# A change to a kernel

A Trainium2 kernel in Tile for eight cores. Each change is traced through the code before it is run; then its result is given, and at the end why.

## The inputs

From the reference program:

~~~python
kernel_name = 'mk_adj_preln_d4_adj_r2_0491ed'
~~~

The reference program's inputs, by name, type and shape, before any split over the cores:

~~~text
x: bfloat16 [64, 128, 128]
adj: bfloat16 [64, 128, 128]
L0_gnn_W: bfloat16 [128, 128]
L0_gnn_b: bfloat16 [128]
L1_gnn_W1: bfloat16 [128, 64]
L1_gnn_b1: bfloat16 [128]
L1_gnn_W2: bfloat16 [128, 128]
L1_gnn_b2: bfloat16 [128]
L1_gnn_Wa: bfloat16 [128, 128]
L1_gnn_Wd1: bfloat16 [128, 128]
L1_gnn_bd1: bfloat16 [128]
L1_gnn_Wd2: bfloat16 [128, 128]
L1_gnn_bd2: bfloat16 [128]
L2_gnn_W1: bfloat16 [128, 128]
L2_gnn_b1: bfloat16 [128]
L2_gnn_W2: bfloat16 [128, 128]
L2_gnn_b2: bfloat16 [128]
L2_gnn_W_ih: bfloat16 [384, 128]
L2_gnn_W_hh: bfloat16 [384, 128]
L2_gnn_b_ih: bfloat16 [384]
L2_gnn_b_hh: bfloat16 [384]
L3_gnn_W: bfloat16 [256, 128]
L3_gnn_b: bfloat16 [128]
~~~

## The kernel

This version passes the check below.

~~~python
import math
import numpy as np
import concourse.bass as bass
import concourse.tile as tile
from concourse import mybir
BF = mybir.dt.bfloat16
F32 = mybir.dt.float32
ALU = mybir.AluOpType
ACTF = mybir.ActivationFunctionType
AX = mybir.AxisListType
G = 8
HG = 4
N = 128
CAPS = [128] * 6 + [122, 112, 98, 82, 64, 48, 36, 26, 18, 18, 8, 8] + [4] * 8
OFFS = [sum(CAPS[:k]) for k in range(len(CAPS) + 1)]
S = OFFS[-1]
CH = [(0, 4), (4, 8), (8, len(CAPS))]
LN2 = math.log(2.0)
def input_shard_spec():
    sh = (("core_a", "core_b", "hbm"), None, None)
    return {"x": sh, "adj": sh}
def runs_of_equal_caps(k0, k1):
    k = k0
    while k < k1:
        e = k
        while e < k1 and CAPS[e] == CAPS[k]:
            e += 1
        yield k, e
        k = e
def kernel(tc, ins, outs):
    nc = tc.nc
    out = outs[0]
    from contextlib import ExitStack
    with tc.block(schedule_with_timeline_sim=True), ExitStack() as es:
        cp = es.enter_context(tc.sbuf_pool(name="const", bufs=1))
        sp = es.enter_context(tc.sbuf_pool(name="main", bufs=1))
        wp = es.enter_context(tc.sbuf_pool(name="work", bufs=2))
        wl = es.enter_context(tc.sbuf_pool(name="loop", bufs=3))
        pc = es.enter_context(tc.psum_pool(name="pc", bufs=1))
        cur = [0]
        def view(t, shape):
            flat = t[:, 0, :] if len(t.shape) == 3 else t[:, :]
            n = int(np.prod(shape[1:]))
            names = " ".join("abc"[:len(shape) - 1])
            return flat[0:shape[0], 0:n].rearrange(f"p ({names}) -> p {names}", **{"abc"[i]: shape[i + 1] for i in range(len(shape) - 1)}) \
                if len(shape) > 2 else flat[0:shape[0], 0:n]
        def wide(dt=F32):
            return pc.tile([N, 2, 512] if dt is F32 else [N, 2, 1024], dt, tag="W", name="pcw", bufs=3)
        def psum(shape, dt=F32, w=False):
            if w or cur[0] == "W":
                return view(wide(dt), shape)
            return view(pc.tile([N, 512] if dt is F32 else [N, 1024], dt, tag=f"c{cur[0]}", name="pcc"), shape)
        def short(n=HG):
            return wp.tile([N, HG, N], BF, tag="short", name="short", bufs=20)[:, 0:n, :]
        last, free_tables = [], []
        def table(ins):
            if last and not free_tables:
                tc.add_manual_dep(ins.ins, last[-1].ins.name,
                                  mybir.DependencyInfo(mybir.DependencyClass.NoSync, mybir.DependencyReason.DATA), reason="table order")
            last.append(ins)
        V, A, P, T = nc.vector, nc.scalar, nc.gpsimd, nc.tensor
        an = [sp.tile([N, HG, N], BF, name=f"an{h}") for h in range(2)]
        xn = [sp.tile([N, HG, N], BF, name=f"xn{h}") for h in range(2)]
        for h in range(2):
            nc.sync.dma_start(out=an[h][:], in_=ins["adj"][h * HG:(h + 1) * HG].rearrange("b i j -> i b j"))
        for h in range(2):
            nc.scalar.dma_start(out=xn[h][:], in_=ins["x"][h * HG:(h + 1) * HG].rearrange("b i j -> i b j"))
        wn = cp.tile([N, 13, N], BF, name="wn")
        w0 = cp.tile([N, N], BF, name="w0")
        br = cp.tile([14, N], BF, name="br")
        w3 = cp.tile([N, 2, N], BF, name="w3")
        def load_bias(nm, row, r):
            nc.gpsimd.dma_start(out=br[row:row + r, :], in_=ins[nm][:].rearrange("(a f) -> a f", a=r))
        iof = cp.tile([N, N], F32, name="iof")
        iop = cp.tile([N, 1], F32, name="iop")
        nc.gpsimd.iota(iof[:], pattern=[[1, N]], base=0, channel_multiplier=0, allow_small_or_imprecise_dtypes=True)
        nc.gpsimd.iota(iop[:], pattern=[[0, 1]], base=0, channel_multiplier=1, allow_small_or_imprecise_dtypes=True)
        nc.sync.dma_start(out=wn[:, 0, 0:64], in_=ins["L1_gnn_W1"][:])
        nc.sync.dma_start(out=wn[:, 1, :], in_=ins["L1_gnn_W2"][:])
        nc.sync.dma_start(out=w0[:], in_=ins["L0_gnn_W"][:])
        for k, nm in enumerate(("L0_gnn_b", "L1_gnn_b1", "L1_gnn_b2", "L1_gnn_bd1", "L1_gnn_bd2", "L2_gnn_b1", "L2_gnn_b2")):
            load_bias(nm, k, 1)
        load_bias("L2_gnn_b_ih", 7, 3)
        load_bias("L2_gnn_b_hh", 10, 3)
        load_bias("L3_gnn_b", 13, 1)
        for k, nm in enumerate(("L1_gnn_Wa", "L1_gnn_Wd1", "L1_gnn_Wd2", "L2_gnn_W1", "L2_gnn_W2")):
            nc.sync.dma_start(out=wn[:, 2 + k, :], in_=ins[nm][:])
        nc.sync.dma_start(out=wn[:, 7:10, :], in_=ins["L2_gnn_W_ih"][:].rearrange("(a o) h -> o a h", a=3))
        nc.sync.dma_start(out=wn[:, 10:13, :], in_=ins["L2_gnn_W_hh"][:].rearrange("(a o) h -> o a h", a=3))
        nc.sync.dma_start(out=w3[:], in_=ins["L3_gnn_W"][:].rearrange("(a d) o -> d a o", a=2))
        ident = cp.tile([N, N], BF, name="ident")
        upper = cp.tile([N, N], BF, name="upper")
        ones = cp.tile([N, N], BF, name="ones")
        iob = cp.tile([N, N], BF, name="iob")
        tie = cp.tile([1, HG, N], BF, name="tie")
        tiec = cp.tile([N, 1], F32, name="tiec")
        db = cp.tile([N, 1], F32, name="db")
        mh = cp.tile([N, G], F32, name="mh")
        def constants():
            V.memset(ones[:], 1.0)
            V.memset(mh[:], -0.5)
            V.tensor_copy(out=iob[:], in_=iof[:])
            V.tensor_scalar(out=ident[:], in0=iob[:], scalar1=iop[:], scalar2=None, op0=ALU.is_equal)
            V.tensor_scalar(out=upper[:], in0=iob[:], scalar1=iop[:], scalar2=None, op0=ALU.is_ge)
            for b in range(HG):
                V.tensor_scalar(out=tie[0:1, b, :], in0=iof[0:1, :], scalar1=-1.0 / 256, scalar2=None, op0=ALU.mult)
            V.tensor_scalar(out=tiec[:], in0=iop[:], scalar1=-1.0 / 256, scalar2=None, op0=ALU.mult)
            V.tensor_scalar(out=db[0:64], in0=iop[0:64], scalar1=-math.sqrt(0.5), scalar2=None, op0=ALU.mult)
            V.tensor_scalar(out=db[64:128], in0=iop[64:128], scalar1=64.0, scalar2=-math.sqrt(0.5), op0=ALU.subtract, op1=ALU.mult)
        at, perm, permT, dn, oh, ohe, oha = [], [], [], [], [], [], []
        dks, rks = [], []
        def structure(h):
            w = h == 0
            mn = wp.tile([N, HG, N], BF, name="mn")
            dk = sp.tile([N, HG], F32, name=f"dk{h}")
            dks.append(dk)
            for b in range(HG):
                V.tensor_scalar(out=mn[:, b, :], in0=an[h][:, b, :], scalar1=0.0, scalar2=None, op0=ALU.not_equal, op1=ALU.add,
                                accum_out=dk[:, b:b + 1])
            key = wp.tile([N, HG], F32, name="key")
            V.tensor_scalar(out=key[:], in0=dk[:], scalar1=tiec[:], scalar2=None, op0=ALU.add)
            dkb = wp.tile([N, HG], BF, name="dkb")
            V.tensor_copy(out=dkb[:], in_=dk[:])
            dg = wp.tile([N, HG], F32, name="dg")
            junka = wp.tile([N, N], BF, name="junka")
            for b in range(HG):
                A.activation(out=junka[:], in_=an[h][:, b, :], func=ACTF.Copy, accum_out=dg[:, b:b + 1])
            yield
            pk = psum([N, HG, N], F32, w)
            for b in range(HG):
                T.matmul(pk[:, b, :], lhsT=dkb[:, b:b + 1].broadcast_to([N, N]), rhs=ident[:], start=True, stop=False)
                T.matmul(pk[:, b, :], lhsT=ones[0:1, :], rhs=tie[:, b, :], start=False, stop=True)
            rk = sp.tile([N, HG], F32, name=f"rk{h}")
            rks.append(rk)
            junk = wp.tile([N, N], BF, name="junk")
            pm = sp.tile([N, HG, N], BF, name=f"pm{h}")
            for b in range(HG):
                V.tensor_scalar(out=junk[:], in0=pk[:, b, :], scalar1=key[:, b:b + 1], scalar2=None, op0=ALU.is_gt,
                                op1=ALU.add, accum_out=rk[:, b:b + 1])
                V.tensor_scalar(out=pm[:, b, :], in0=iob[:], scalar1=rk[:, b:b + 1], scalar2=None, op0=ALU.is_equal)
            perm.append(pm)
            dge = wp.tile([N, HG], F32, name="dge")
            P.tensor_scalar(out=dge[:], in0=dg[:], scalar1=1e-8, scalar2=None, op0=ALU.add)
            d = sp.tile([N, HG], F32, name=f"dn{h}")
            P.tensor_tensor(out=d[:], in0=dge[:], in1=mh[:, 0:HG], op=ALU.pow)
            dn.append(d)
            yield
            p2 = psum([N, HG, N], F32, w)
            for b in range(HG):
                T.matmul(p2[:, b, :], lhsT=an[h][:, b, :], rhs=pm[:, b, :], start=True, stop=True)
            ap = wp.tile([N, HG, N], BF, name="ap")
            A.copy(out=ap[:], in_=p2[:])
            ap2 = wp.tile([N, HG, N], BF, name="ap2")
            A.activation(out=ap2[:], in_=p2[:], func=ACTF.Square)
            mp = wp.tile([N, HG, N], BF, name="mp")
            V.tensor_scalar(out=mp[:], in0=ap[:], scalar1=0.0, scalar2=None, op0=ALU.not_equal)
            yield
            pr = psum([N, HG, N], F32, w)
            T.matmul(pr[:], lhsT=upper[:], rhs=mp[:], start=True, stop=True)
            rm = wp.tile([N, HG, N], BF, name="rm")
            V.tensor_tensor(out=rm[:], in0=pr[:], in1=mp[:], op=ALU.mult)
            yield
            o = sp.tile([N, HG, S], BF, name=f"oh{h}")
            oe = sp.tile([N, HG, S], BF, name=f"oe{h}")
            oa = sp.tile([N, HG, S], BF, name=f"oa{h}")
            oh.append(o)
            ohe.append(oe)
            oha.append(oa)
            def times(fac, dst, eng, ka, kb, b0, b1):
                for k0, k1 in runs_of_equal_caps(ka, kb):
                    c, n = CAPS[k0], k1 - k0
                    eng.tensor_tensor(
                        out=dst[:, b0:b1, OFFS[k0]:OFFS[k1]].rearrange("p b (n c) -> p b n c", n=n),
                        in0=o[:, b0:b1, OFFS[k0]:OFFS[k1]].rearrange("p b (n c) -> p b n c", n=n),
                        in1=fac[:, b0:b1, 0:c].unsqueeze(2).broadcast_to([N, b1 - b0, n, c]), op=ALU.mult)
            for k0, k1 in CH:
                for k in range(k0, k1):
                    c = CAPS[k]
                    V.tensor_scalar(out=o[:, :, OFFS[k]:OFFS[k] + c], in0=rm[:, :, 0:c], scalar1=float(k + 1), scalar2=None,
                                    op0=ALU.is_equal)
                times(ap, oe, V, k0, k1, 0, HG)
                yield
                if h == 0 and k0 < CH[2][0]:
                    times(ap2, oa, P, k0, k1, 0, HG)
            p3 = psum([N, HG, N], BF, w)
            for b in range(HG):
                T.transpose(p3[:, b, :], pm[:, b, :], ident[:])
            t = sp.tile([N, HG, N], BF, name=f"pmT{h}")
            A.copy(out=t[:], in_=p3[:])
            permT.append(t)
            yield
            p1 = psum([N, HG, N], BF)
            for b in range(HG):
                T.transpose(p1[:, b, :], an[h][:, b, :], ident[:])
            t = sp.tile([N, HG, N], BF, name=f"at{h}")
            A.copy(out=t[:], in_=p1[:])
            at.append(t)
            yield
            def late():
                for k0, k1 in CH if h else CH[2:]:
                    times(ap2, oa, P, k0, k1, 0, HG)
                    yield
            squares[h] = late
        squares = {}
        def later(h):
            yield from squares[h]()
        wt = cp.tile([N, 13, N], BF, name="wt")
        bc = cp.tile([N, 14], F32, name="bc")
        rs2 = cp.tile([N, 1], F32, name="rs2")
        b2f = cp.tile([N, 1], F32, name="b2f")
        brz = cp.tile([N, 2], F32, name="brz")
        w3c = cp.tile([N, 2, N], BF, name="w3c")
        def weights_first():
            V.tensor_copy(out=wn[:, 0, 64:128], in_=wn[:, 0, 0:64])
            pw = psum([N, 2, N], BF)
            for k in range(2):
                T.transpose(pw[:, k, :], wn[:, k, :], ident[:])
            A.copy(out=wt[:, 0:2, :], in_=pw)
            pb = psum([N, 14], BF)
            T.transpose(pb, br[:], ident[0:14, 0:14])
            V.tensor_copy(out=bc[:], in_=pb)
            V.reduce_sum(out=rs2[:], in_=wn[:, 1, :], axis=AX.X)
            V.tensor_scalar(out=b2f[:], in0=rs2[:], scalar1=-LN2, scalar2=bc[:, 2:3], op0=ALU.mult, op1=ALU.add)
        def weights_rest():
            for k0, k1 in ((2, 7), (7, 13)):
                pw = psum([N, k1 - k0, N], BF)
                for k in range(k0, k1):
                    T.transpose(pw[:, k - k0, :], wn[:, k, :], ident[:])
                A.copy(out=wt[:, k0:k1, :], in_=pw)
            P.tensor_tensor(out=brz[:], in0=bc[:, 7:9], in1=bc[:, 10:12], op=ALU.add)
            P.tensor_tensor(out=w3c[:, 0, :], in0=w3[:, 0, :], in1=w3[:, 1, :], op=ALU.subtract)
            P.tensor_copy(out=w3c[:, 1, :], in_=w3[:, 1, :])
        def sel(k):
            return ident[0:14, k:k + 1].broadcast_to([14, N])
        def bias(out, k, n=HG, start=True):
            T.matmul(out, lhsT=sel(k), rhs=br[:, :].unsqueeze(1).broadcast_to([14, n, N]), start=start, stop=False)
        def stats(src, n):
            st = wp.tile([N, HG, 6], F32, name="st", bufs=4)
            mv = wp.tile([N, HG, 2], F32, name="mv", bufs=4)
            for b in range(n):
                V.bn_stats(out=st[:, b, :], in_=src[:, b, :])
            for b in range(n):
                V.bn_aggr(out=mv[:, b, :], in_=st[:, b, :])
            ve = wp.tile([N, HG], F32, name="ve", bufs=4)
            P.tensor_scalar(out=ve[:, 0:n], in0=mv[:, 0:n, 1], scalar1=1e-5, scalar2=None, op0=ALU.add)
            rs = wp.tile([N, HG], F32, name="rs", bufs=4)
            P.tensor_tensor(out=rs[:, 0:n], in0=ve[:, 0:n], in1=mh[:, 0:n], op=ALU.pow)
            return mv, rs
        def norm(src, n=HG):
            mv, rs = stats(src, n)
            y = short(n)
            for b in range(n):
                V.tensor_scalar(out=y[:, b, :], in0=src[:, b, :], scalar1=mv[:, b, 0:1], scalar2=rs[:, b:b + 1],
                                op0=ALU.subtract, op1=ALU.mult)
            return y
        def to_T(src, n=HG, keep=False):
            p = psum([N, n, N], BF)
            for b in range(n):
                T.transpose(p[:, b, :], src[:, b, :], ident[:])
            t = wp.tile([N, HG, N], BF, name="h2T", bufs=3)[:, 0:n, :] if keep else short(n)
            A.activation(out=t, in_=p[:], func=ACTF.Relu)
            return t
        x1 = []
        def layer0(h):
            dd = short()
            for b in range(HG):
                A.activation(out=dd[:, b, :], in_=ident[:], func=ACTF.Copy, scale=dn[h][:, b:b + 1])
            p = psum([N, HG, N])
            for b in range(HG):
                T.matmul(p[:, b, :], lhsT=an[h][:, b, :], rhs=dd[:, b, :], start=True, stop=True)
            ats = short()
            A.copy(out=ats, in_=p[:])
            yield
            mv, rs = stats(xn[h], HG)
            r2 = wp.tile([N, HG], F32, name="r2")
            P.tensor_tensor(out=r2[:], in0=rs[:], in1=dn[h][:], op=ALU.mult)
            r3 = wp.tile([N, HG], F32, name="r3")
            P.tensor_tensor(out=r3[:], in0=mv[:, :, 0], in1=r2[:], op=ALU.mult)
            nb = wp.tile([N, HG], F32, name="nb")
            P.tensor_scalar(out=nb[:], in0=r3[:], scalar1=-1.0, scalar2=None, op0=ALU.mult)
            hd = short()
            for b in range(HG):
                A.activation(out=hd[:, b, :], in_=xn[h][:, b, :], func=ACTF.Relu, scale=r2[:, b:b + 1], bias=nb[:, b:b + 1])
            yield
            p = psum([N, HG, N])
            for b in range(HG):
                T.matmul(p[:, b, :], lhsT=hd[:, b, :], rhs=ats[:, b, :], start=True, stop=True)
            sT = short()
            A.copy(out=sT, in_=p[:])
            yield
            po = psum([N, HG, N])
            T.matmul(po[:], lhsT=ident[:], rhs=xn[h][:], start=True, stop=False)
            bias(po[:], 0, start=False)
            for b in range(HG):
                T.matmul(po[:, b, :], lhsT=sT[:, b, :], rhs=w0[:], start=False, stop=(b == HG - 1))
            t = sp.tile([N, HG, N], BF, name=f"x1{h}")
            A.copy(out=t[:], in_=po[:])
            x1.append(t)
            yield
        gs = []
        def basis(h):
            for q in range(2):
                g = sp.tile([N, S], BF, name=f"g{h}{q}")
                pk = wp.tile([N, S], BF, name="packed")
                for part in (CH[0:2], CH[2:3]):
                    pe = wide()
                    s0 = OFFS[part[0][0]]
                    for ci, (k0, k1) in enumerate(part):
                        lo, hi = OFFS[k0], OFFS[k1]
                        for u in range(2):
                            T.matmul(pe[64 * u:64 * u + 64, ci, 0:hi - lo], lhsT=ones[:, 0:64], rhs=ohe[h][:, 2 * q + u, lo:hi],
                                     start=True, stop=True)
                    e0 = OFFS[part[-1][1]]
                    flat = pe[:].rearrange("p a c -> p (a c)")[:, 0:e0 - s0]
                    table(A.activation(out=g[:, s0:e0], in_=flat, func=ACTF.Derivative_Erf, bias=db[:], scale=math.sqrt(0.5) * 63.0 / 5.0))
                    if h == 0:
                        A.copy(out=pk[:, s0:e0], in_=flat)
                    else:
                        V.tensor_copy(out=pk[:, s0:e0], in_=flat)
                    yield
                for u in range(2):
                    for v in range(2):
                        nc.sync.dma_start(out=ohe[h][64 * v:64 * v + 64, 2 * q + u, :], in_=pk[64 * u:64 * u + 64, :])
                gs.append(g)
        rfs = []
        def layer1_pre(h):
            y = norm(x1[h])
            yield
            h1T = to_T(y)
            yield
            p = psum([N, HG, N])
            for b in range(HG):
                T.matmul(p[:, b, :], lhsT=h1T[:, b, :], rhs=wt[:, 2, :], start=True, stop=True)
            rf = short()
            A.copy(out=rf[:], in_=p[:])
            rfs.append(rf)
            yield
        def layer1(h):
            rf = rfs[h]
            acc = psum([N, HG, N])
            items = [(q, k0, k1) for q in range(2) for k0, k1 in CH]
            hs, msgs = {}, {}
            for i in range(len(items) + 2):
                if i < len(items):
                    q, k0, k1 = items[i]
                    lo, hi = OFFS[k0], OFFS[k1]
                    w = hi - lo
                    g = gs[2 * h + q]
                    p1 = wide()
                    for u in range(2):
                        T.matmul(p1[:, u, 0:w], lhsT=wt[64 * u:64 * u + 64, 0, :], rhs=g[64 * u:64 * u + 64, lo:hi], start=True, stop=True)
                    hh = wl.tile([N, 2, 512], BF, name="hh")
                    table(A.activation(out=hh[:, :, 0:w], in_=p1[:, :, 0:w], func=ACTF.Softplus, bias=bc[:, 1:2], scale=math.sqrt(math.pi) / 2))
                    p3 = wide()
                    for u in range(2):
                        T.matmul(p3[:, u, 0:w], lhsT=rf[:, 2 * q + u, :], rhs=oha[h][:, 2 * q + u, lo:hi], start=True, stop=True)
                    gg = wl.tile([N, 2, 512], BF, name="gg")
                    if i % 2 == 1:
                        V.tensor_copy(out=gg[:, :, 0:w], in_=p3[:, :, 0:w])
                    else:
                        A.copy(out=gg[:, :, 0:w], in_=p3[:, :, 0:w])
                    hs[i] = (hh, gg)
                if 1 <= i <= len(items):
                    q, k0, k1 = items[i - 1]
                    w = OFFS[k1] - OFFS[k0]
                    hh, gg = hs.pop(i - 1)
                    p2 = wide()
                    for u in range(2):
                        T.matmul(p2[:, u, 0:w], lhsT=wt[:, 1, :], rhs=hh[:, u, 0:w], start=True, stop=True)
                    msg = wl.tile([N, 2, 512], BF, name="msg")
                    V.scalar_tensor_tensor(out=msg[:, :, 0:w], in0=p2[:, :, 0:w], scalar=b2f[:], in1=gg[:, :, 0:w], op0=ALU.add, op1=ALU.mult)
                    msgs[i - 1] = msg
                if i >= 2:
                    q, k0, k1 = items[i - 2]
                    msg = msgs.pop(i - 2)
                    for k in range(k0, k1):
                        c, a = CAPS[k], OFFS[k] - OFFS[k0]
                        T.matmul(acc[:, 2 * q:2 * q + 2, 0:c], lhsT=wt[:, 3, :], rhs=msg[:, :, a:a + c], start=(k == 0),
                                 stop=(k == len(CAPS) - 1))
                    if k1 == len(CAPS):
                        zf = wp.tile([N, 2, N], F32, tag="wide", name="zf", bufs=4)
                        table(A.activation(out=zf[:], in_=acc[:, 2 * q:2 * q + 2, :], func=ACTF.Softplus, bias=bc[:, 3:4], scale=1.0))
                        zT = short(2)
                        V.tensor_scalar(out=zT, in0=zf[:], scalar1=-LN2, scalar2=None, op0=ALU.add)
                        zs[h, q] = zT
                yield
        zs = {}
        x2 = [sp.tile([N, HG, N], BF, name=f"x2{h}") for h in range(2)]
        def layer1_post(h, b0, b1):
            n = b1 - b0
            p = psum([N, n, N])
            for b in range(b0, b1):
                T.matmul(p[:, b - b0, :], lhsT=zs[h, b // 2][:, b % 2, :], rhs=wt[:, 4, :], start=True, stop=True)
            y2 = short(n)
            A.copy(out=y2, in_=p[:])
            yield
            p = psum([N, n, N])
            bias(p[:], 4, n)
            for b in range(n):
                T.matmul(p[:, b, :], lhsT=permT[h][:, b0 + b, :], rhs=y2[:, b, :], start=False, stop=(b == n - 1))
            V.tensor_tensor(out=x2[h][:, b0:b1, :], in0=p[:], in1=x1[h][:, b0:b1, :], op=ALU.add)
            yield
        x3 = [sp.tile([N, HG, N], BF, name=f"x3{h}") for h in range(2)]
        mid = {}
        def layer2a(h, b0, b1):
            n = b1 - b0
            y = norm(x2[h][:, b0:b1, :], n)
            yield
            hT = to_T(y, n, True)
            yield
            p = psum([N, n, N])
            T.matmul(p[:], lhsT=wt[:, 5, :], rhs=hT, start=True, stop=True)
            m1 = short(n)
            A.activation(out=m1, in_=p[:], func=ACTF.Relu, bias=bc[:, 5:6], scale=1.0)
            yield
            p = psum([N, n, N])
            bias(p[:], 6, n)
            for b in range(n):
                T.matmul(p[:, b, :], lhsT=m1[:, b, :], rhs=wt[:, 6, :], start=False, stop=(b == n - 1))
            m2 = short(n)
            V.tensor_scalar(out=m2, in0=p[:], scalar1=0.0, scalar2=None, op0=ALU.max)
            yield
            p = psum([N, n, N])
            for b in range(n):
                T.matmul(p[:, b, :], lhsT=m2[:, b, :], rhs=at[h][:, b0 + b, :], start=True, stop=True)
            mg = wp.tile([N, HG, N], BF, name="mg", bufs=3)[:, 0:n, :]
            V.tensor_scalar(out=mg, in0=p[:], scalar1=0.0, scalar2=None, op0=ALU.max)
            for a in range(b0, b1, 2):
                mid[h, a] = hT[:, a - b0:a - b0 + 2, :], mg[:, a - b0:a - b0 + 2, :]
            yield
        def layer2b(h, b0, b1):
            n = b1 - b0
            hT, mg = mid[h, b0]
            w = psum([N, 2, 2, N])
            T.matmul(w[:, 0], lhsT=wt[:, 10, :], rhs=hT, start=True, stop=False)
            T.matmul(w[:, 0], lhsT=wt[:, 7, :], rhs=mg, start=False, stop=True)
            T.matmul(w[:, 1], lhsT=wt[:, 11, :], rhs=hT, start=True, stop=False)
            T.matmul(w[:, 1], lhsT=wt[:, 8, :], rhs=mg, start=False, stop=True)
            r = short(n)
            table(A.activation(out=r, in_=w[:, 0], func=ACTF.Sigmoid, bias=brz[:, 0:1], scale=1.0))
            z = short(n)
            table(A.activation(out=z, in_=w[:, 1], func=ACTF.Sigmoid, bias=brz[:, 1:2], scale=1.0))
            yield
            w = psum([N, 2, 2, N])
            T.matmul(w[:, 0], lhsT=wt[:, 12, :], rhs=hT, start=True, stop=True)
            T.matmul(w[:, 1], lhsT=wt[:, 9, :], rhs=mg, start=True, stop=False)
            t1 = short(n)
            V.scalar_tensor_tensor(out=t1, in0=w[:, 0], scalar=bc[:, 12:13], in1=r, op0=ALU.add, op1=ALU.mult)
            T.matmul(w[:, 1], lhsT=ident[:], rhs=t1, start=False, stop=True)
            nn = short(n)
            table(A.activation(out=nn, in_=w[:, 1], func=ACTF.Tanh, bias=bc[:, 9:10], scale=1.0))
            yield
            d = short(n)
            V.tensor_tensor(out=d, in0=hT, in1=nn, op=ALU.subtract)
            d2 = short(n)
            V.tensor_tensor(out=d2, in0=d, in1=z, op=ALU.mult)
            p = psum([N, n, N])
            for b in range(n):
                T.matmul(p[:, b, :], lhsT=nn[:, b, :], rhs=ident[:], start=(b == 0), stop=False)
            for b in range(n):
                T.matmul(p[:, b, :], lhsT=d2[:, b, :], rhs=ident[:], start=False, stop=(b == n - 1))
            V.tensor_tensor(out=x3[h][:, b0:b1, :], in0=p[:], in1=x2[h][:, b0:b1, :], op=ALU.add)
            yield
        pqs, mine, every = {}, {}, {}
        def layer3_pre(h, b0, b1):
            y = norm(x3[h][:, b0:b1, :], 2)
            yield
            hT = to_T(y, 2)
            yield
            pq = wp.tile([N, 2, 2, N], BF, name="pq", bufs=3)
            p = psum([N, 2, 2, N])
            bias(p[:, :, 0, :], 13, 2)
            for u in range(2):
                for a in range(2):
                    T.matmul(p[:, u, a, :], lhsT=hT[:, u, :], rhs=w3c[:, a, :], start=False, stop=(u == 1 and a == 1))
            A.copy(out=pq[:], in_=p[:])
            pqs[h, b0] = pq
            yield
        def layer3(h, b0, b1):
            pq = pqs[h, b0]
            vv = oha[h][:, b0:b1, :]
            for ci, (k0, k1) in enumerate(CH):
                lo, hi = OFFS[k0], OFFS[k1]
                w = hi - lo
                p1 = wide()
                for u in range(2):
                    T.matmul(p1[:, u, 0:w], lhsT=pq[:, u, 1, :], rhs=oh[h][:, b0 + u, lo:hi], start=True, stop=False)
                    for ka, kb in runs_of_equal_caps(k0, k1):
                        c, n = CAPS[ka], kb - ka
                        mm = T.matmul(p1[:, u, OFFS[ka] - lo:OFFS[kb] - lo], lhsT=pq[:, u, 0, :],
                                 rhs=perm[h][:, b0 + u, 0:c].unsqueeze(1).broadcast_to([N, n, c]), start=False, stop=(kb == k1))
                rl = wl.tile([N, 2, 512], BF, name="rl")
                A.activation(out=rl[:, :, 0:w], in_=p1[:, :, 0:w], func=ACTF.Relu)
                eng = P if ci == 1 and b0 == 0 else V
                eng.tensor_tensor(out=vv[:, :, lo:hi], in0=ohe[h][:, b0:b1, lo:hi], in1=rl[:, :, 0:w], op=ALU.mult)
                yield
            pes[h, b0] = mm
            yield
        pes = {}
        def folds(h, b0, b1):
            vv = oha[h][:, b0:b1, :]
            def slot(k, n=1):
                return vv[:, :, OFFS[k]:OFFS[k] + n * CAPS[k]]
            def fold(a, b):
                V.tensor_tensor(out=a, in0=a, in1=b, op=ALU.max)
            fold(slot(0, 2), slot(2, 2))
            fold(slot(18, 4), slot(22, 4))
            fold(slot(12)[:, :, 0:CAPS[13]], slot(13))
            fold(slot(10)[:, :, 0:CAPS[11]], slot(11))
            fold(slot(8)[:, :, 0:CAPS[9]], slot(9))
            fold(slot(18, 2), slot(20, 2))
            fold(slot(14), slot(15))
            fold(slot(16), slot(17))
            fold(slot(8)[:, :, 0:CAPS[10]], slot(10))
            fold(slot(12)[:, :, 0:CAPS[14]], slot(14))
            fold(slot(18), slot(19))
            fold(slot(0, 2), slot(4, 2))
            fold(slot(16)[:, :, 0:CAPS[18]], slot(18))
            fold(slot(8)[:, :, 0:CAPS[12]], slot(12))
            fold(slot(6)[:, :, 0:CAPS[7]], slot(7))
            fold(slot(0), slot(1))
            fold(slot(8)[:, :, 0:CAPS[16]], slot(16))
            fold(slot(0)[:, :, 0:CAPS[6]], slot(6))
            fold(slot(0)[:, :, 0:CAPS[8]], slot(8))
            yield
        def close(h, b0, b1, after=None):
            vv = oha[h][:, b0:b1, :]
            pt = psum([N, 2, N], BF)
            for u in range(2):
                t = T.transpose(pt[:, u, :], vv[:, u, 0:N], ident[:])
                if after in pes:
                    tc.add_manual_dep(t.ins, pes[after].ins.name,
                                      mybir.DependencyInfo(mybir.DependencyClass.NoSync, mybir.DependencyReason.DATA), reason="PE order")
            mr = short(2)
            A.activation(out=mr, in_=pt[:], func=ACTF.Relu)
            yield
            finish(h, b0, mr, [permT[h][:, b0 + u, :] for u in range(2)])
            yield
        def finish(h, b0, mr, order):
            p = psum([N, 2, N])
            for u in range(2):
                for e in range(2):
                    T.matmul(p[64 * u:64 * u + 64, e, :], lhsT=ident[:, e:N:2], rhs=x3[h][:, b0 + u, :], start=(e == 0), stop=False)
            for u in range(2):
                for e in range(2):
                    T.matmul(p[64 * u:64 * u + 64, e, :], lhsT=order[u][:, e:N:2], rhs=mr[:, u, :], start=False, stop=(e == 1))
            t = sp.tile([N, 2 * N], BF, name=f"mine{h}{b0}")
            V.tensor_copy(out=t[:], in_=p[:].rearrange("p e f -> p (e f)"))
            mine[h, b0] = t
        def send(h, b0, b1):
            ev = sp.tile([N, 8, 2 * N], BF, name=f"every{h}{b0}")
            with tc.collective(replica_groups=[list(range(8))], shared_outs=[ev[:]], sems=1) as cc:
                (recv,) = cc.sems
                cc.remote_dma_broadcast_einops(ev[:], mine[h, b0][:], remote_sem=recv, repeat="R p f -> S p R f")
                cc.wait_inc(recv, 16, acquire=[ev[:]])
            ov = out.rearrange("(r h q u) (p e) f -> h q u p r (e f)", r=8, h=2, q=2, u=2, e=2)
            for u in range(2):
                eng = nc.sync if u == 0 or h == 0 else nc.scalar
                eng.dma_start(out=ov[h, b0 // 2, u], in_=ev[64 * u:64 * u + 64])
            yield
        short_of_slots = []
        def flag():
            caps = cp.tile([N, len(CAPS)], F32, name="caps")
            for k, e in runs_of_equal_caps(0, len(CAPS)):
                P.memset(caps[:, k:e], float(CAPS[k]))
            over = cp.tile([N, 2, HG], BF, name="over")
            for h in range(2):
                has = wp.tile([N, HG, len(CAPS)], F32, name="has")
                V.tensor_tensor(out=has[:], in0=caps[:].unsqueeze(1).broadcast_to([N, HG, len(CAPS)]),
                                in1=rks[h][:].unsqueeze(2).broadcast_to([N, HG, len(CAPS)]), op=ALU.is_gt)
                cnt = wp.tile([N, HG], F32, name="cnt")
                V.reduce_sum(out=cnt[:], in_=has[:], axis=AX.X)
                V.tensor_tensor(out=over[:, h, :], in0=dks[h][:], in1=cnt[:], op=ALU.is_gt)
            p = psum([16, G])
            T.matmul(p, lhsT=ones[:, 0:16], rhs=over[:].rearrange("p h b -> p (h b)"), start=True, stop=True)
            own = cp.tile([16, G], BF, name="own")
            V.tensor_copy(out=own[:], in_=p)
            each = cp.tile([16, 8, G], BF, name="each")
            with tc.collective(replica_groups=[list(range(8))], shared_outs=[each[:]], sems=1) as cc:
                (recv,) = cc.sems
                cc.remote_dma_broadcast_einops(each[:], own[:], remote_sem=recv, repeat="R p f -> S p R f")
                cc.wait_inc(recv, 16, acquire=[each[:]])
            anyf = cp.tile([1, 1], F32, name="anyf")
            V.reduce_max(out=anyf[:], in_=each[0:1].rearrange("p r f -> p (r f)"), axis=AX.X)
            anyi = cp.tile([1, 1], mybir.dt.int32, name="anyi")
            V.tensor_copy(out=anyi[:], in_=anyf[:])
            short_of_slots.append(nc.values_load(anyi[:], min_val=0, max_val=N))
        def dense():
            with tc.If(short_of_slots[0] > 0), tc.sbuf_pool(name="dense", bufs=1) as dp:
                free_tables.append(True)
                cur[0] = 0
                def run(stage, *where):
                    for _ in stage(*where):
                        pass
                def rows(h, b, i):
                    pa = psum([N, 4, N])
                    for e in range(4):
                        T.matmul(pa[:, e, :], lhsT=ident[:, bass.ds(i + e, 1)].broadcast_to([N, N]), rhs=an[h][:, b, :], start=True, stop=True)
                    return pa
                def dense_layer1(h, b, h1T):
                    p = psum([N, N])
                    T.matmul(p, lhsT=wt[:, 2, :], rhs=h1T[:, b, :], start=True, stop=True)
                    rfT = dp.tile([N, N], F32, name="rfT")
                    V.tensor_copy(out=rfT[:], in_=p)
                    ys = dp.tile([N, N], F32, name="ys")
                    with tc.For_i(0, N, 4) as i:
                        pa = rows(h, b, i)
                        g = wp.tile([N, 4, N], BF, tag="short", name="dgauss", bufs=20)[0:64]
                        A.activation(out=g, in_=pa[0:64], func=ACTF.Derivative_Erf, bias=db[0:64], scale=math.sqrt(0.5) * 63.0 / 5.0)
                        sq = wl.tile([N, 4, N], F32, tag="hh", name="dsq")
                        A.activation(out=sq[:], in_=pa, func=ACTF.Square)
                        p1 = view(wide(), [N, 4, N])
                        T.matmul(p1, lhsT=wt[0:64, 0, :], rhs=g, start=True, stop=True)
                        hh = short()
                        A.activation(out=hh[:], in_=p1, func=ACTF.Softplus, bias=bc[:, 1:2], scale=math.sqrt(math.pi) / 2)
                        p2 = view(wide(), [N, 4, N])
                        T.matmul(p2, lhsT=wt[:, 1, :], rhs=hh[:], start=True, stop=True)
                        ms = wl.tile([N, 4, N], F32, tag="msg", name="dms")
                        V.scalar_tensor_tensor(out=ms[:], in0=p2, scalar=b2f[:], in1=sq[:], op0=ALU.add, op1=ALU.mult)
                        mr = wl.tile([N, 4, N], F32, tag="gg", name="dmr")
                        V.tensor_tensor(out=mr[:], in0=ms[:], in1=rfT[:].unsqueeze(1).broadcast_to([N, 4, N]), op=ALU.mult)
                        V.reduce_sum(out=ys[:, bass.ds(i, 4)], in_=mr[:], axis=AX.X)
                    yb = dp.tile([N, N], BF, name="yb")
                    V.tensor_copy(out=yb[:], in_=ys[:])
                    p = psum([N, N])
                    T.matmul(p, lhsT=wt[:, 3, :], rhs=yb[:], start=True, stop=True)
                    zf = dp.tile([N, N], F32, name="dzf")
                    A.activation(out=zf[:], in_=p, func=ACTF.Softplus, bias=bc[:, 3:4], scale=1.0)
                    zT = dp.tile([N, N], BF, name="dzT")
                    V.tensor_scalar(out=zT[:], in0=zf[:], scalar1=-LN2, scalar2=None, op0=ALU.add)
                    p = psum([N, 1, N])
                    bias(p, 4, 1)
                    T.matmul(p[:, 0, :], lhsT=zT[:], rhs=wt[:, 4, :], start=False, stop=True)
                    V.tensor_tensor(out=x2[h][:, b, :], in0=p[:, 0, :], in1=x1[h][:, b, :], op=ALU.add)
                def dense_layer3(h, b0):
                    pq = pqs[h, b0]
                    mx = dp.tile([N, 2, N], F32, name="mx")
                    for u in range(2):
                        with tc.For_i(0, N, 4) as i:
                            pa = rows(h, b0 + u, i)
                            p1 = view(wide(), [N, 4, N])
                            T.matmul(p1, lhsT=pq[:, u, 1, :], rhs=ident[:].unsqueeze(1).broadcast_to([N, 4, N]), start=True, stop=False)
                            T.matmul(p1, lhsT=pq[:, u, 0, :], rhs=ident[:, bass.ds(i, 4)].unsqueeze(2).broadcast_to([N, 4, N]), start=False, stop=True)
                            rl = wl.tile([N, 4, N], F32, tag="rl", name="drl")
                            A.activation(out=rl[:], in_=p1, func=ACTF.Relu)
                            pr = wl.tile([N, 4, N], F32, tag="msg", name="dpr")
                            V.tensor_tensor(out=pr[:], in0=rl[:], in1=pa, op=ALU.mult)
                            V.reduce_max(out=mx[:, u, bass.ds(i, 4)], in_=pr[:], axis=AX.X)
                    mb = dp.tile([N, 2, N], BF, name="mb")
                    V.tensor_copy(out=mb[:], in_=mx[:])
                    pt = psum([N, 2, N], BF)
                    for u in range(2):
                        T.transpose(pt[:, u, :], mb[:, u, :], ident[:])
                    mr = short(2)
                    A.copy(out=mr, in_=pt)
                    finish(h, b0, mr, [ident[:], ident[:]])
                for h in range(2):
                    h1T = to_T(norm(x1[h]), HG, True)
                    for b in range(HG):
                        dense_layer1(h, b, h1T)
                    run(layer2a, h, 0, HG)
                    for b0 in (0, 2):
                        run(layer2b, h, b0, b0 + 2)
                        run(layer3_pre, h, b0, b0 + 2)
                        dense_layer3(h, b0)
                        run(send, h, b0, b0 + 2)
        def chain(bank, *stages):
            for stage, *where in stages:
                for _ in stage(*where):
                    yield bank
        def wait(n):
            for _ in range(n):
                yield
        def call(f):
            f()
            yield
        def weave(*gens):
            live = [(c, chain(c, *st)) for c, *st in gens]
            while live:
                for item in list(live):
                    cur[0] = item[0]
                    if next(item[1], None) is None:
                        live.remove(item)
        lo, hi, al = (0, 2), (2, 4), (0, 4)
        E = mybir.EngineType
        with tc.manual_schedule(engines={E.DVE, E.Pool}):
            constants()
            weave((0, (structure, 0)))
        with tc.manual_schedule(engines={E.Pool}):
            weave((0, (call, weights_first), (basis, 0), (layer0, 0), (call, weights_rest), (layer1_pre, 0), (later, 0)))
            weave((1, (structure, 1), (basis, 1)))
            flag()
        with tc.manual_schedule(engines={E.Pool}):
            weave((0, (layer1, 0)), (1, (layer0, 1), (layer1_pre, 1)), (1, (later, 1)))
        weave((1, (layer1, 1)), (0, (layer1_post, 0, *al), (layer2a, 0, *al)), ("W", (wait, 6), (layer1_post, 1, *lo), (layer2a, 1, *lo)))
        with tc.manual_schedule(engines={E.PE}):
            weave((1, (layer1_post, 1, *hi), (layer2a, 1, *hi), (layer2b, 1, *hi), (layer3_pre, 1, *hi)), (0, (layer2b, 0, *lo), (layer3_pre, 0, *lo)),
                  ("W", (layer2b, 0, *hi), (layer3_pre, 0, *hi)), ("W", (layer2b, 1, *lo), (layer3_pre, 1, *lo)))
            weave(("W", (layer3, 0, *lo), (folds, 0, *lo)), ("W", (layer3, 0, *hi), (folds, 0, *hi)))
            weave((0, (layer3, 1, *lo), (folds, 1, *lo)), (1, (close, 0, *lo, (1, 0)), (send, 0, *lo), (close, 0, *hi, (1, 0)), (send, 0, *hi)))
            weave(("W", (layer3, 1, *hi), (folds, 1, *hi), (close, 1, *hi), (send, 1, *hi)), (0, (wait, 3), (close, 1, *lo, (1, 2)), (send, 1, *lo)))
        dense()
~~~

## The check

Each version is built for the chip and then run in the instruction-level simulator with its race detector on. The run must end, and the outputs must be finite and agree with the reference within bounds. A version can fail by a data race, a semaphore race, a deadlock, NaN or inf, wrong values, a read of memory that it has not written, or a refusal by the build. The simulator fills memory that was never written with NaN and refuses most reads of bytes that still belong to an earlier tile. Tile gives a tile its slot at its first write; tiles of one tag take their slots in the order in which the code first writes them, while other ready work may be reordered; a deadlock over slots is found when the kernel is built.

## Change 1, to the kernel above

~~~diff
--- before.py
+++ after.py
@@ -693,7 +693,7 @@
         with tc.manual_schedule(engines={E.Pool}):
             weave((0, (layer1, 0)), (1, (layer0, 1), (layer1_pre, 1)), (1, (later, 1)))
         weave((1, (layer1, 1)), (0, (layer1_post, 0, *al), (layer2a, 0, *al)), ("W", (wait, 6), (layer1_post, 1, *lo), (layer2a, 1, *lo)))
-        with tc.manual_schedule(engines={E.PE}):
+        with tc.manual_schedule(engines={E.DVE}):
             weave((1, (layer1_post, 1, *hi), (layer2a, 1, *hi), (layer2b, 1, *hi), (layer3_pre, 1, *hi)), (0, (layer2b, 0, *lo), (layer3_pre, 0, *lo)),
                   ("W", (layer2b, 0, *hi), (layer3_pre, 0, *hi)), ("W", (layer2b, 1, *lo), (layer3_pre, 1, *lo)))
             weave(("W", (layer3, 0, *lo), (folds, 0, *lo)), ("W", (layer3, 0, *hi), (folds, 0, *hi)))
~~~

### Trace

1. The diff has one hunk. The second-to-last schedule context goes from `tc.manual_schedule(engines={E.PE})` to `engines={E.DVE}`. It covers four `weave` calls: the tail of half 1, `layer2b`, `layer3_pre`, `layer3`, `folds`, `close`, `send`. No tile, shape, tag, semaphore or index changes. TensorE order becomes the scheduler's choice, and VectorE is held to code order. Affected tags include `W` (3), `c0`, `c1`, `short` (20), `rl` (3), `pq` (3), `h2T` (3), `mg` (3).

2. Is the argument legal? `constants()` already runs under `engines={E.DVE, E.Pool}`, so the name and the set form exist. `E.PE` is simply no longer used. This closes.

3. Can VectorE in code order wait for something later in the code? Data edges point backward, so only slots can point forward. PSUM first: `layer2b` writes `w`, reads it in two Sigmoids, then yields. `layer3` writes `p1`, reads it in the Relu, then yields. Each PSUM tile dies inside its own segment, so a later tile on `c0`, `c1` or `W` waits only on earlier code.

4. `short`: a `layer2b` chain carries `r` and `z` across one yield, then `z` and `nn`; `layer3_pre` carries `y`, then `hT`. Four chains holding two or three each, plus `zs[1, 1]`, stay below 20. `h2T` and `mg` are each written by three calls here: (0, al), (1, lo), (1, hi). That is exactly three slots.

5. `pq` is different: four `layer3_pre` calls, three slots. Chain lengths in the first weave are 2+5+3+3 = 13 rounds for (1, hi) and 3+3 = 6 for the others. (0, lo), (0, hi) and (1, lo) take slots in round 6. In round 13 `A.copy(out=pq[:], in_=p[:])` for (1, hi) needs a slot whose readers are in `layer3`, later in the code. This is a forward edge.

6. Does that edge close a cycle? The copy is on ScalarE, which neither version fixes. It waits for `layer3(0, lo)` or `layer3(0, hi)` matmuls. Those need `W` tiles, the Relu into `rl`, and the multiply on VectorE or GpSimd. Earlier VectorE work includes (1, hi)'s `norm`, which reads `x3`, not `pq`. The blocked copy holds only a `c1` tile, and the next `c1` user is `close(0, lo)` in the third weave. `layer3` calls `wide()` whatever `cur[0]` is. No path returns, so there is no cycle.

7. Third weave on VectorE: chunk multiplies of `layer3(1, lo)` alternate with `V.tensor_copy(out=t[:], in_=p[:]...)` from `finish`. In round 1 `after in pes` is false for (0, lo). For (0, hi), in round 4, chain 0 has just set `pes[1, 0]`, so the manual edge points to an earlier matmul whose `rl` multiply is also earlier in VectorE order. In the last weave (1, 2) is set in round 4 before `close(1, lo)`, which waited 3. These edges stay acyclic.

8. Free TensorE order: could PSUM groups mix? `layer2b` opens `w[:, 0]` and `w[:, 1]` in one bank, both with `start=True`. The Trainium skill (PSUM) states that a second start clears the whole bank's bits over the quadrants, so `w[:, 1]` starting between the two `w[:, 0]` matmuls would lose the `hT` term. `hT` is ready before `mg`, so readiness alone would allow it. Dependencies, however, are kept at bank level: same-bank TensorE pairs keep queue order, which the listed tracking supplies for one tensor. That keeps the four matmuls in code order.

9. The same question holds for `start=(b == 0)` in `layer2b`, `start=(e == 0)` in `finish`, and the bias in `layer3_pre`: later columns rely on the first matmul's clear. The first write takes the slot and same-bank order follows. `finish` puts `u` in different quadrants, whose bits are separate. Column tiles may share a bank; both use all 128 rows, so no row-tile conflict arises.

10. Data races: semaphores are derived from the final order. A VectorE read of `w[:, 0]` against a TensorE write to `w[:, 1]` is a cross-engine pair in one bank and is serialised. `send` keeps its `wait_inc(recv, 16, ...)`, and `t` is the only source its broadcast reads. No semaphore arithmetic moves.

11. The forecast is a pass. The riskiest access is the interleaved start in `w[:, 1]` under free TensorE order, closed by bank-level ordering. Second is the fourth `pq`, which closes because `layer3` takes `wide()` and not `c1`. Remaining doubt is how strictly the scheduler keeps same-bank order, and slot deadlock.

Verdict before the run: it passes the check (chance of passing: 79 in 100).

### Result

The version passed the check.

## Why change 1 passed

A near version deadlocked:

~~~text
concourse.bass_interp.DeadlockException: Deadlock detected!
Tile pcw_1447 (needed by I-1448, InstMatmult from kernel.py::487) is waiting for a slot of tag 'W' of pool 'pc' (bufs=3); all of that tag's slots are held by pcw_1419, pcw_1427, pcw_1435.
Tile pq_1411 (needed by I-1418, InstTensorCopy from kernel.py::476) is waiting for a slot of tag 'pq' (without tag= or offset=, a tile's tag is its name) of pool 'work' (bufs=3); all of that tag's slots are held by pq_1337, pq_1345, pq_1353.
If the tiles on a line above must be live at the same time, raise bufs= for their tag or give some of them another tag.
[cut]
~~~

From that version to this one:

~~~diff
--- before.py
+++ after.py
@@ -694,5 +694,5 @@
             weave((0, (layer1, 0)), (1, (layer0, 1), (layer1_pre, 1)), (1, (later, 1)))
         weave((1, (layer1, 1)), (0, (layer1_post, 0, *al), (layer2a, 0, *al)), ("W", (wait, 6), (layer1_post, 1, *lo), (layer2a, 1, *lo)))
-        with tc.manual_schedule(engines={E.Activation}):
+        with tc.manual_schedule(engines={E.DVE}):
             weave((1, (layer1_post, 1, *hi), (layer2a, 1, *hi), (layer2b, 1, *hi), (layer3_pre, 1, *hi)), (0, (layer2b, 0, *lo), (layer3_pre, 0, *lo)),
                   ("W", (layer2b, 0, *hi), (layer3_pre, 0, *hi)), ("W", (layer2b, 1, *lo), (layer3_pre, 1, *lo)))
~~~

The tightest place is the `pq` tag: `bufs=3`, but four `layer3_pre` calls. The fourth `A.copy(out=pq[:], in_=p[:])`, for (1, hi), needs a slot whose readers are `layer3` matmuls later in the code. It runs on ScalarE, as does `layer3`'s `A.activation(out=rl[:, :, 0:w], ...)`, the only reader of each `W` tile `p1` there.

With `engines={E.Activation}`, ScalarE kept code order, so those Relus stood behind the blocked copy. The message shows both ends: `pq_1411` (needed by I-1418) finds its three slots held, and `pcw_1447` (needed by I-1448) finds all three `W` slots held. The held `pcw_1419`, `pcw_1427` and `pcw_1435` are numbered directly after I-1418, so they are the first three `p1` tiles of `layer3`, which await those Relus. The `pq` readers then cannot finish and no slot is freed.

`engines={E.DVE}` leaves ScalarE order free, so the Relus can pass the copy, `W` turns over, and `layer3` frees a `pq` slot. Holding VectorE to code order adds no such edge: no VectorE instruction before the multiplies of `layer3(0, lo)` and `layer3(0, hi)` depends on the fourth `pq`, directly or through others. The kernel before the change, with `E.PE`, also left ScalarE free.

The rule comes from the code and the message: an engine held in code order must not meet a slot wait whose release needs its own later instruction. Tile finds that deadlock while building, so nothing reaches a chip.

The trace in hindsight. Steps 5 and 6 decided it: four `pq` writes, three slots, copy in round 13, and ScalarE free to run the Relus first.

Step 1 misplaces the context: it is the last of the four `tc.manual_schedule` contexts, not the second-to-last.

Step 4 is false twice. "holding two or three each": at `d2` a `layer2b` chain holds `z`, `nn`, `d` and `d2`, four; four such chains plus `zs[1, 1]` give 17, still below 20. "written by three calls here": only (1, hi) of `layer2a` lies in the changed context; (0, al) and (1, lo) are earlier.

Steps 8 and 9 rested on an assumed builder order for TensorE pairs in one bank. The pass settles that and the slot doubt for this build and simulator run only. Step 11 credits `wide()` for closing the fourth `pq`, but the deadlocked version has that too; the free ScalarE order of step 6 is what closes it.

To carry over. When the engine held to code order changes, find each tag with more live tiles than slots, and check that neither the engine writing the extra tile, if it is held, nor another held engine with an instruction that depends on that write, directly or through others, need run a later instruction in its order before a slot is freed.
